# A change to a kernel

A Trainium2 kernel in raw Bass. Each change is traced through the code before it is run; then its result is given, and at the end why.

## The inputs

From the reference program:

~~~python
kernel_name = 'mk_gnn_ffn_d4_gnn_r8_067c78'
~~~

The reference program's inputs, by name, type and shape:

~~~text
x: float32 [1250, 512]
src: int32 [40000]
dst: int32 [40000]
L0_gnn_W_l: float32 [512, 512]
L0_gnn_W_r: float32 [512, 512]
L0_gnn_b: float32 [512]
L0_ffn_Wg: float32 [512, 8]
L0_ffn_bg: float32 [8]
L0_ffn_W1: float32 [8, 512, 256]
L0_ffn_b1: float32 [8, 256]
L0_ffn_W2: float32 [8, 256, 512]
L0_ffn_b2: float32 [8, 512]
L0_ffn_Ws1: float32 [512, 256]
L0_ffn_bs1: float32 [256]
L0_ffn_Ws2: float32 [256, 512]
L0_ffn_bs2: float32 [512]
L1_gnn_alpha: float32 []
L1_gnn_W: float32 [512, 512]
L1_gnn_b: float32 [512]
L1_ffn_gate_w: float32 [1, 512, 8]
L1_ffn_experts: float32 [8, 512, 512]
L2_gnn_W_qkv: float32 [1536, 512]
L2_gnn_b_qkv: float32 [1536]
L2_gnn_W_ff: float32 [512, 512]
L2_gnn_b_ff: float32 [512]
L2_ffn_gfc1_w: float32 [512, 512]
L2_ffn_gfc1_b: float32 [512]
L2_ffn_gfc2_w: float32 [8, 512]
L2_ffn_gfc2_b: float32 [8]
L2_ffn_W1: float32 [256, 512]
L2_ffn_b1: float32 [256]
L2_ffn_W2: float32 [512, 256]
L2_ffn_b2: float32 [512]
L2_ffn_ln_g: float32 [512]
L2_ffn_ln_b: float32 [512]
L2_ffn_tv_W1: float32 [8, 256, 512]
L2_ffn_tv_b1: float32 [8, 256]
L2_ffn_tv_W2: float32 [8, 512, 256]
L2_ffn_tv_b2: float32 [8, 512]
L2_ffn_tv_ln_g: float32 [8, 512]
L2_ffn_tv_ln_b: float32 [8, 512]
L3_gnn_wc: float32 [512, 512]
L3_gnn_wn: float32 [512, 512]
L3_gnn_bias: float32 [512]
L3_ffn_router_w: float32 [512, 8]
L3_ffn_router_b: float32 [8]
L3_ffn_gate_up_proj: float32 [8, 512, 2048]
L3_ffn_gate_up_proj_bias: float32 [8, 2048]
L3_ffn_down_proj: float32 [8, 1024, 512]
L3_ffn_down_proj_bias: float32 [8, 512]
~~~

## The kernel

This version passes the check below. Parts that the changes do not touch are left out, as marked.

~~~python
import numpy as np
import concourse.bass as bass
from concourse import mybir
from concourse.alu_op_type import AluOpType as ALU
from contextlib import ExitStack
F32, F16, I32 = mybir.dt.float32, mybir.dt.float16, mybir.dt.int32
ACT = mybir.ActivationFunctionType
AX = mybir.AxisListType
N, D, E = 1250, 512, 8
P, NT = 125, 10
KD = D // 128
EDGES = 40000
# ... lines 13 to 15 left out
class Kernel:
    def __init__(self, nc, dram):
        self.nc, self.d, self.ctx = nc, dram, ExitStack()
        self.layer_sems = None
    def sb(self, name, shape, dt=F32, ctx=None):
        return (ctx or self.ctx).enter_context(self.nc.sbuf_tensor(name, shape, dt))
    def ps(self, name, shape, ctx):
        return ctx.enter_context(self.nc.psum_tensor(name, shape, F32))
    def sem(self, name):
        if self.layer_sems is None:
            return self.ctx.enter_context(self.nc.semaphore(name))
        self.layer_sems.append(self.nc.alloc_semaphore(name))
        return self.layer_sems[-1]
# ... lines 29 to 35 left out
def build_adjacency(k):
    nc, d = k.nc, k.d
    with ExitStack() as ctx:
# ... lines 39 to 44 left out
        iota = k.sb("iota", [P, N], F16, ctx)
# ... lines 46 to 65 left out
        def _(pool):
            nc.gpsimd.memset(k.ident[:], 0.0)
            pool.drain()
            nc.gpsimd.affine_select(out=k.ident[:], in_=k.ident[:], compare_op=ALU.not_equal, fill=1.0, base=0,
                                    pattern=[[-1, 128]], channel_multiplier=1).then_inc(ident_ok, 1)
            nc.gpsimd.memset(one[:], 1.0).then_inc(iota_ok, 1)
            nc.gpsimd.iota(iota[:], pattern=[[1, N]], base=0, channel_multiplier=0,
                           allow_small_or_imprecise_dtypes=True).then_inc(iota_ok, 1)
# ... lines 74 to 112 left out
        def _(pe):
# ... lines 114 to 128 left out
            with pe.Fori(0, G // 2) as gg:
                for u in range(2):
# ... lines 131 to 133 left out
                    with pe.Fori(first, end) as t:
                        i = pe.snap(item, min_val=0, max_val=G * NT)
                        half = pe.snap(i % 2)
# ... lines 137 to 150 left out
        def _(dve):
# ... lines 152 to 169 left out
            dve.sem_inc(acc_free, 2)
            dve.sem_inc(acc_ok, 4)
            dve.sem_inc(group_done, 1)
# ... lines 173 to 183 left out
            with dve.Fori(0, G // 2) as gg:
                for u in range(2):
# ... lines 186 to 190 left out
                    with dve.Fori(first, end) as t:
                        i = dve.snap(item, min_val=0, max_val=G * NT)
                        half = dve.snap(i % 2)
                        dve.wait_ge(acc_ok, i + 5)
                        nc.vector.tensor_tensor(k.adj[:, bass.ds(t, 1), :], k.adj[:, bass.ds(t, 1), :],
                                                acc[:, bass.ds(half, 1), 0:N], ALU.add).then_inc(acc_free, 1)
                        dve.reg_add(item, item, 1)
                        dve.drain()
def tile_cols(t):
    return slice(t * P, (t + 1) * P)
class Norm:
    def __init__(self, k, name, ctx):
# ... lines 203 to 208 left out
        self.var_ok, self.std_ok, self.y_ok, self.yT_ps, self.yT_ok = k.norm_sems
        self.layer, self.base = k.norms, k.norms * NT
        k.norms += 1
    def vector(self, dve):
# ... lines 213 to 223 left out
        with dve.Fori(0, NT) as t:
            nc.vector.tensor_scalar(k.y[:, bass.ds(t, 1), :], k.x[:, bass.ds(t, 1), :],
                                    self.mean_var[:, bass.ds(t, 1), 0], self.rstd[:, bass.ds(t, 1), 0],
                                    ALU.subtract, ALU.mult).then_inc(self.y_ok, 1)
        dve.drain()
    def scalar(self, act):
# ... lines 230 to 232 left out
        for t in range(NT):
            act.wait_ge(self.yT_ps, self.base + t + 1)
            nc.scalar.copy(k.yT[:, :, tile_cols(t)],
                           k.bank[:, 6 + t % 2, 0:KD * P].rearrange("p (f n) -> p f n", f=KD)).then_inc(self.yT_ok, 1)
    def tensor(self, pe):
        nc, k = self.k.nc, self.k
        for t in range(NT):
            pe.wait_ge(self.y_ok, self.base + t + 1)
            if t >= 2:
                pe.wait_ge(self.yT_ok, self.base + t - 1)
# ... lines 243 to 246 left out
def graph_layer(k, name, kind):
    nc, d = k.nc, k.d
    first = kind == "sage"
    with ExitStack() as ctx:
        norm = Norm(k, name, ctx)
# ... lines 252 to 258 left out
        w_in, adjT_ps, adjT_ok, z_ps, z_ok, own_ps, own_ok, pre_ok, sum_ps, h_ok, gate_ok, done = k.graph_sems
        base, own_base, w_base = k.graphs * NT, k.graphs_own * NT, k.graphs * 48
# ... lines 261 to 268 left out
        def _(sp):
            if kind == "sum":
                sp.dma_start(k.adj[:], k.adj_saved).then_inc(k.adj_in, 16)
            sp.dma_start(w_agg[:], d[weights[0]].rearrange("(f p) n -> p f n", p=128)).then_inc(w_in, 16)
            if w_self is not None:
                sp.dma_start(w_self[:], d[weights[1]].rearrange("(f p) n -> p f n", p=128)).then_inc(w_in, 16)
            else:
                sp.dma_start(alpha[:], d["L1_gnn_alpha"].partition_broadcast(P)).then_inc(w_in, 16)
            sp.dma_start(bias[:], d[weights[2]].partition_broadcast(P)).then_inc(w_in, 16)
        @block.tensor
        def _(pe):
# ... lines 280 to 289 left out
            pe.wait_ge(w_in, w_base + 48)
            if first:
                pe.wait_ge(adjT_ok, NT)
            for t in range(NT):
                pe.wait_ge(norm.yT_ok, norm.base + t + 1)
                if t >= 2:
                    pe.wait_ge(z_ok, base + t - 1)
# ... lines 297 to 300 left out
            for t in range(NT):
# ... lines 302 to 308 left out
                pe.wait_ge(z_ok, base + NT)
                if kind == "sum" and t == 0:
                    pe.wait_ge(k.adj_in, 16)
                if t >= 2:
                    pe.wait_ge(h_ok, base + t - 1)
# ... lines 314 to 318 left out
        def _(act):
            if first:
                for s in range(NT):
# ... lines 322 to 325 left out
                    nc.scalar.copy(k.adjT[:, s, 8 * P:N], k.bank[0:P, b + 2, 0:2 * P]).then_inc(adjT_ok, 1)
            norm.scalar(act)
            for t in range(NT):
                act.wait_ge(z_ps, base + t + 1)
                nc.scalar.copy(k.z[0:P, t, :], k.bank[0:P, t % 2, :]).then_inc(z_ok, 1)
            for t in range(NT):
                if w_self is not None:
# ... lines 333 to 335 left out
                    nc.scalar.copy(own[:, t % 2, :], k.bank[0:P, 4 + t % 2, :]).then_inc(own_ok, 1)
# ... lines 337 to 340 left out
        def _(dve):
# ... lines 342 to 344 left out
            dve.wait_ge(w_in, w_base + 48)
# ... lines 346 to 356 left out
            for t in range(NT):
                dve.wait_ge(sum_ps, base + t + 1)
                if w_self is not None:
                    dve.wait_ge(own_ok, own_base + t + 1)
                    nc.vector.scalar_tensor_tensor(out=h[:], in0=k.bank[0:P, 2 + t % 2, :], scalar=scale[:, t, :],
                                                   in1=own[:, t % 2, :], op0=ALU.mult, op1=ALU.add).then_inc(h_ok, 1)
                    dve.wait_ge(h_ok, base + t + 1)
# ... lines 364 to 369 left out
                else:
                    nc.vector.scalar_tensor_tensor(out=h[:], in0=k.bank[0:P, 2 + t % 2, :], scalar=scale[:, t, :],
                                                   in1=bias[:], op0=ALU.mult, op1=ALU.add).then_inc(h_ok, 1)
                    dve.wait_ge(h_ok, base + t + 1)
# ... lines 374 to 377 left out
                dve.wait_ge(done, base + t + 1)
class Router:
    def __init__(self, k, name, w_gate, b_gate, ctx, extra=0):
# ... lines 381 to 386 left out
        self.share = k.sb(f"{name}_share", [P, NT, E + extra], F32, ctx)
# ... lines 388 to 390 left out
        self.above, self.equal = (spare[:, i * table:(i + 1) * table].rearrange("p (t e o) -> p t e o", t=NT, e=E)
                                  for i in range(2))
# ... lines 393 to 396 left out
        self.turn = k.routers
# ... lines 398 to 401 left out
    def gpsimd(self, pool):
# ... lines 403 to 405 left out
        nc.gpsimd.affine_select(out=self.earlier[:], in_=self.earlier[:], compare_op=ALU.is_gt, fill=0.0, base=0,
                                pattern=[[1, E], [-1, E]], channel_multiplier=0).then_inc(self.earlier_ok, 1)
    def tensor_logits(self, pe, norm):
        nc, k = self.k.nc, self.k
        pe.wait_ge(self.gate_in, 32 * self.turn + 32)
        pe.wait_ge(norm.yT_ok, norm.base + NT)
# ... lines 412 to 416 left out
    def scalar_exp(self, act):
        act.wait_ge(self.shift_ok, self.turn + 1)
        self.k.nc.scalar.activation(self.logit[:], self.logit[:], ACT.Exp).then_inc(self.exp_ok, 1)
    def vector(self, dve, chosen_ok=None):
        nc, k, wide = self.k.nc, self.k, [P, NT, E, E]
        dve.wait_ge(self.logit_ps, self.turn + 1)
        dve.wait_ge(self.gate_in, 32 * self.turn + 32)
        dve.wait_ge(self.earlier_ok, self.turn + 1)
# ... lines 425 to 434 left out
        nc.vector.tensor_tensor(self.logit[:], self.logit[:], self.best[:].unsqueeze(2).broadcast_to([P, NT, E]),
                                ALU.subtract).then_inc(self.shift_ok, 1)
# ... lines 437 to 443 left out
        dve.wait_ge(self.exp_ok, self.turn + 1)
# ... lines 445 to 456 left out
        dve.sem_inc(self.share_ok, 1)
    def tensor_shares(self, pe):
        nc, k = self.k.nc, self.k
        pe.wait_ge(self.share_ok, self.turn + 1)
# ... lines 461 to 464 left out
    def scalar_shares(self, act):
        nc, k = self.k.nc, self.k
        act.wait_ge(self.shareT_ps, self.turn + 1)
        nc.scalar.copy(self.shareT[:, 0:8 * P].rearrange("p (b n) -> p b n", b=2), k.bank[0:E + self.extra, 4:6, 0:4 * P])
        nc.scalar.copy(self.shareT[:, 8 * P:N], k.bank[0:E + self.extra, 6, 0:2 * P]).then_inc(self.shareT_ok, 1)
TOKENS = [(0, 417), (417, 417), (834, N - 834)]
def routed_layer(k, name, kind):
# ... lines 472 to 475 left out
    with ExitStack() as ctx:
        norm = Norm(k, name, ctx)
# ... lines 478 to 485 left out
        if gated:
# ... lines 487 to 490 left out
            half = k.sb(f"{name}_half", [128, 2, 417], F32, ctx)
        else:
            hT = k.z[:].rearrange("p t d -> p (t d)")[:, 0:FH * N].rearrange("p (f n) -> p f n", f=FH)
        w1_in = [k.sem(f"{name}_w1_in{u}") for u in range(2)]
        w2_in = [k.sem(f"{name}_w2_in{u}") for u in range(2)]
        b_in, first_done = k.sem(f"{name}_b_in"), k.sem(f"{name}_first_done")
        first_ps, hidden_ok = k.sem(f"{name}_first_ps"), k.sem(f"{name}_hidden_ok")
        out_ps, out_used, bias_ok, sig_ok = (k.sem(f"{name}_{s}") for s in ("out_ps", "out_used", "bias_ok", "sig_ok"))
        added = k.sem(f"{name}_added")
# ... lines 500 to 505 left out
        def _(sp):
# ... lines 507 to 513 left out
            for e in range(2):
                sp.dma_start(w1[:, e], src1[:, e]).then_inc(w1_in[e], 16)
                if e == 0:
                    sp.dma_start(b1[:, 0:E], d["L3_ffn_gate_up_proj_bias_P" if gated else "L0_ffn_b1_P"]).then_inc(b_in, 16)
                    sp.dma_start(b2[0:E], d["L3_ffn_down_proj_bias" if gated else "L0_ffn_b2"]).then_inc(b_in, 16)
                    if not gated:
                        sp.dma_start(b1[:, E:E + 1], d["L0_ffn_bs1_P"]).then_inc(b_in, 16)
                        sp.dma_start(b2[E:E + 1], d["L0_ffn_bs2"].unsqueeze(0)).then_inc(b_in, 16)
                sp.dma_start(w2[:, e], src2[:, e]).then_inc(w2_in[e], 16)
            with sp.Fori(1, E // 2) as h:
                for u in range(2):
# ... lines 525 to 527 left out
                    sp.wait_ge(out_ps, (e - 1) * NT)
                    sp.dma_start(w2[:, u:u + 1], src2[:, bass.ds(e, 1)]).then_inc(w2_in[u], 16)
            if not gated:
                sp.wait_ge(first_done, E - 1)
                sp.dma_start(w1[:, 0], view1(d["L0_ffn_Ws1"])).then_inc(w1_in[0], 16)
                sp.wait_ge(out_ps, (E - 1) * NT)
# ... lines 534 to 538 left out
        def _(pe):
            norm.tensor(pe)
            router.tensor_logits(pe, norm)
            def expert(e, turn, u):
                pe.wait_ge(w1_in[u], turn * 16 + 16)
                for n in range(STEPS):
                    f, (c0, cn) = n // 3, TOKENS[n % 3]
                    pe.wait_ge(hidden_ok, e * STEPS + n + 1)
                    for part in range(2 if gated else 1):
                        b = n % RING1 * (2 if gated else 1) + part
                        for kk in range(KD):
                            col = (part * FH + f) * 128
                            last = nc.tensor.matmul(k.bank[:, b, 0:cn], w1[:, u, kk, col:col + 128],
                                                    k.yT[:, kk, c0:c0 + cn], start=(kk == 0), stop=(kk == KD - 1))
                    last.then_inc(first_ps, 1)
                pe.wait_ge(hidden_ok, (e + 1) * STEPS + RING1)
                pe.wait_ge(w2_in[u], turn * 16 + 16)
                pe.sem_inc(first_done, 1)
                for t in range(NT):
                    pe.wait_ge(out_used, e * NT + t + 1)
                    for f in range(FH):
                        last = nc.tensor.matmul(k.bank[0:P, 4 + (t + 2 * u) % 4, :],
                                                hT[:, f, tile_cols(t)], w2[:, u, f, :],
                                                start=(f == 0), stop=(f == FH - 1))
                    last.then_inc(out_ps, 1)
            with pe.Fori(0, E // 2) as h:
                for u in range(2):
                    expert(h * 2 + u, h, u)
            if not gated:
                expert(E, E // 2, 0)
            pe.wait_ge(out_used, RING2 + (E + extra) * NT)
            router.tensor_shares(pe)
            pe.wait_ge(router.shareT_ok, router.turn + 1)
            pe.wait_ge(b_in, 32 if gated else 64)
            for t in range(NT):
                if t >= 2:
                    pe.wait_ge(added, t - 1)
                nc.tensor.matmul(k.bank[0:P, t % 2, :], router.shareT[:, tile_cols(t)], b2[:],
                                 start=True, stop=True).then_inc(out_ps, 1)
        @block.scalar
        def _(act):
            norm.scalar(act)
# ... lines 581 to 584 left out
            def expert(e, u):
                act.drain()
                bias = b1_gate if gated else b1
                nc.scalar.copy(b1_now[:, u:u + 1, 0:FH], bias[:, bass.ds(e, 1), :])
                act.drain()
                for n in range(STEPS):
                    f, (c0, cn) = n // 3, TOKENS[n % 3]
                    act.wait_ge(first_ps, e * STEPS + n + 1)
                    if gated:
                        nc.scalar.activation(sig[:, n % 2, 0:cn], k.bank[:, n % 2 * 2, 0:cn], ACT.Sigmoid,
                                             bias=b1_now[:, u, f:f + 1], scale=1.702).then_inc(sig_ok, 1)
                    else:
                        nc.scalar.activation(hT[:, f, c0:c0 + cn], k.bank[:, n % 3, 0:cn], ACT.Relu,
                                             bias=b1_now[:, u, f:f + 1]).then_inc(hidden_ok, 1)
            with act.Fori(0, E // 2) as h:
                for u in range(2):
                    expert(h * 2 + u, u)
            if not gated:
                expert(E, 0)
            router.scalar_shares(act)
        @block.vector
        def _(dve):
            norm.vector(dve)
            router.vector(dve)
            if gated:
                dve.wait_ge(b_in, 32)
                nc.vector.tensor_scalar(b1_gate[:], b1[:, :, 0:FH], 1.702, None, ALU.mult)
                nc.vector.tensor_scalar(b1_up[:], b1[:, :, FH:FIN], 1.0, None, ALU.add)
                dve.drain()
                dve.sem_inc(bias_ok, 1)
            dve.sem_inc(hidden_ok, RING1)
            dve.sem_inc(out_used, RING2)
            def expert(e, u):
                if gated:
                    for n in range(STEPS):
                        f, (c0, cn) = n // 3, TOKENS[n % 3]
                        dve.wait_ge(sig_ok, e * STEPS + n + 1)
                        nc.vector.scalar_tensor_tensor(out=half[:, n % 2, 0:cn], in0=k.bank[:, n % 2 * 2, 0:cn],
                                                       scalar=b1[:, bass.ds(e, 1), f], in1=sig[:, n % 2, 0:cn],
                                                       op0=ALU.add, op1=ALU.mult)
                        dve.drain()
                        nc.vector.scalar_tensor_tensor(out=hT[:, f, c0:c0 + cn], in0=k.bank[:, n % 2 * 2 + 1, 0:cn],
                                                       scalar=b1_up[:, bass.ds(e, 1), f], in1=half[:, n % 2, 0:cn],
                                                       op0=ALU.add, op1=ALU.mult).then_inc(hidden_ok, 1)
                dve.drain()
                for t in range(NT):
                    dve.wait_ge(out_ps, e * NT + t + 1)
                    nc.vector.scalar_tensor_tensor(out=k.x[:, t, :], in0=k.bank[0:P, 4 + (t + 2 * u) % 4, :],
                                                   scalar=router.share[:, t, bass.ds(e, 1)], in1=k.x[:, t, :],
                                                   op0=ALU.mult, op1=ALU.add).then_inc(out_used, 1)
            with dve.Fori(0, E // 2) as h:
                for u in range(2):
                    expert(h * 2 + u, u)
            if not gated:
                expert(E, 0)
            dve.drain()
            for t in range(NT):
# ... lines 642 to 647 stand in the diff
        norm = Norm(k, name, ctx)
        w_gate = k.sb(f"{name}_w_gate", [128, KD, E], F32, ctx)
        ones = k.sb(f"{name}_ones", [P, P], F32, ctx)
# ... lines 651 to 689 stand in the diff
            pe.wait_ge(gate_in, 16)
            pe.wait_ge(norm.yT_ok, norm.base + NT)
            for t in range(NT):
                for f in range(KD):
                    last = nc.tensor.matmul(k.bank[0:P, 5, t * E:(t + 1) * E], k.yT[:, f, tile_cols(t)], w_gate[:, f, :],
                                            start=(f == 0), stop=(f == KD - 1))
            last.then_inc(gate_ps, 1)
            pe.wait_ge(ones_ok, 1)
            with pe.Fori(0, SINKHORN) as i:
                pe.wait_ge(scaled, i + 1)
                nc.tensor.matmul(k.bank[0:P, 4, 0:NT * E], ones[:], gate[:].rearrange("p t e -> p (t e)"),
                                 start=True, stop=True).then_inc(col_ps, 1)
            pe.wait_ge(scaled, SINKHORN + 1)
            for t in range(NT):
                last = nc.tensor.transpose(k.bank[0:E, t // 4, (t % 4) * P:(t % 4 + 1) * P], gate[:, t, :],
                                           k.ident[0:P, 0:P])
            last.then_inc(gateT_ps, 1)
            pe.wait_ge(taken_ok, 1)
# ... lines 708 to 724 stand in the diff
            dve.wait_ge(gate_ps, 1)
            nc.vector.tensor_scalar(gate[:], k.bank[0:P, 5, 0:NT * E].rearrange("p (t e) -> p t e", t=NT), 1e-10, None,
                                    ALU.max).then_inc(scaled, 1)
            with dve.Fori(0, SINKHORN) as i:
                dve.wait_ge(col_ps, i + 1)
                nc.vector.tensor_reduce(col[:], k.bank[0:P, 4, 0:NT * E].rearrange("p (t e) -> p e t", t=NT), AX.X, ALU.add)
                dve.drain()
                nc.vector.reciprocal(col[:], col[:])
                dve.drain()
                nc.vector.tensor_tensor(gate[:], gate[:], col[:].unsqueeze(1).broadcast_to([P, NT, E]), ALU.mult)
                dve.drain()
                nc.vector.tensor_reduce(row[:], gate[:], AX.X, ALU.add)
                dve.drain()
                nc.vector.reciprocal(row[:], row[:])
                dve.drain()
                nc.vector.tensor_tensor(gate[:], gate[:], row[:].unsqueeze(2).broadcast_to([P, NT, E]),
                                        ALU.mult).then_inc(scaled, 1)
            dve.wait_ge(gateT_ps, 1)
            for c0, b, cn in ((0, 0, 4 * P), (4 * P, 1, 4 * P), (8 * P, 2, 2 * P)):
                nc.vector.tensor_copy(gateT[:, c0:c0 + cn], k.bank[0:E, b, 0:cn])
                nc.vector.tensor_copy(left[:, c0:c0 + cn], k.bank[0:E, b, 0:cn])
            dve.drain()
            with dve.Fori(0, (TOP - 1) // 8) as i:
                nc.vector.max(top[:], left[:])
                dve.drain()
                nc.vector.match_replace(left[:], top[:], left[:], -1.0)
                dve.drain()
            nc.vector.max(top[:], left[:])
            dve.drain()
            least = top[:, (TOP - 1) % 8:(TOP - 1) % 8 + 1]
            nc.vector.tensor_scalar(equal[:], gateT[:], least, None, ALU.is_equal)
            nc.vector.tensor_scalar(left[:], gateT[:], least, None, ALU.is_gt)
            dve.drain()
            nc.vector.tensor_reduce(above[:, 0:1], left[:], AX.X, ALU.add)
            dve.wait_ge(ones_ok, 1)
            nc.vector.tensor_tensor_scan(count[:], equal[:], zeros[:], 0.0, ALU.add, ALU.add)
            dve.drain()
            nc.vector.tensor_scalar(above[:, 1:2], above[:, 0:1], -1.0, float(TOP), ALU.mult, ALU.add)
            dve.drain()
# ... lines 764 to 772 stand in the diff
            dve.drain()
            nc.vector.tensor_scalar(row[:], row[:], 1.0, None, ALU.add)
            nc.vector.tensor_tensor(share[:], share[:], taken[:], ALU.mult)
            dve.drain()
# ... lines 777 to 793 stand in the diff
def attention_layer(k, name):
    nc, d = k.nc, k.d
    PAIRS, STEPS = HEADS // 2, 2 * NT
    with ExitStack() as ctx:
        norm = Norm(k, name, ctx)
        qT = k.sb(f"{name}_qT", [128, PAIRS, N], F32, ctx)
        kT = k.sb(f"{name}_kT", [128, PAIRS, N], F32, ctx)
        v = k.sb(f"{name}_v", [P, NT, D], F32, ctx)
        work = k.sb(f"{name}_work", [128, KD * 3 * D], F32, ctx)
        w_qkv = work[:].rearrange("p (f n) -> p f n", f=KD)
        prob = work[0:P, 0:2 * N].rearrange("p (b n) -> p b n", b=2)
        probT = work[0:P, 2 * N:4 * N].rearrange("p (b s n) -> p b s n", b=2, s=NT)
        w_ff = qT[:].rearrange("p h n -> p (h n)")[:, 0:KD * D].rearrange("p (f n) -> p f n", f=KD)
        q_now = k.sb(f"{name}_q_now", [128, 2, N], F32, ctx)
        b_v = k.sb(f"{name}_b_v", [P, D], F32, ctx)
        b_ff = k.sb(f"{name}_b_ff", [P, D], F32, ctx)
        b_qk = k.sb(f"{name}_b_qk", [128, 12], F32, ctx)
        low = k.sb(f"{name}_low", [P, 2, 3], F32, ctx)
        den_now = k.sb(f"{name}_den_now", [P, 4, 1], F32, ctx)
        den = k.sb(f"{name}_den", [P, HEADS, NT], F32, ctx)
        msg = k.y
        spare = k.y[:].rearrange("p t d -> p (t d)")
        w_in, b_in, spilled, b_ok = (k.sem(f"{name}_{s}") for s in ("w_in", "b_in", "spilled", "b_ok"))
        floor_ok, ln_ok, mask_ok = (k.sem(f"{name}_{s}") for s in ("floor_ok", "ln_ok", "mask_ok"))
        qk_ps, qk_ok, v_ps, v_ok = (k.sem(f"{name}_{s}") for s in ("qk_ps", "qk_ok", "v_ps", "v_ok"))
        q_ok, score_ps, part_ok, prob_ok = (k.sem(f"{name}_{s}") for s in ("q_ok", "score_ps", "part_ok", "prob_ok"))
        probT_ps, probT_a, probT_v = (k.sem(f"{name}_{s}") for s in ("probT_ps", "probT_a", "probT_v"))
        pv_ps, pv_ok, msg_ok, msgT_ps, msgT_ok, ff_in, ff_ps, ff_ok = (
            k.sem(f"{name}_{s}") for s in ("pv_ps", "pv_ok", "msg_ok", "msgT_ps", "msgT_ok", "ff_in", "ff_ps", "ff_ok"))
        seen = k.sem(f"{name}_seen")
        block = ctx.enter_context(nc.Block())
        @block.sync
        def _(sp):
            sp.dma_start(k.adj_saved, k.adj[:]).then_inc(spilled, 16)
            sp.dma_start(w_qkv, d["L2_gnn_W_qkv_T"].rearrange("(f p) n -> p f n", p=128)).then_inc(w_in, 16)
            sp.dma_start(b_qk[:], d["L2_gnn_b_qkv_P"].rearrange("p a f -> p (a f)")).then_inc(b_in, 16)
            sp.dma_start(b_v[:], d["L2_gnn_b_qkv"][2 * D:3 * D].partition_broadcast(P)).then_inc(b_in, 16)
# ... lines 831 to 834 left out
        def _(pool):
# ... lines 836 to 838 left out
            for u in range(2):
                rows = slice(DH * u, DH * (u + 1))
                nc.gpsimd.tensor_copy(q_now[rows, u, :], qT[rows, 0, :]).then_inc(q_ok, 1)
            with pool.Fori(1, PAIRS) as pair:
                for u in range(2):
                    rows = slice(DH * u, DH * (u + 1))
                    pool.drain()
                    pool.wait_ge(score_ps, (pair * STEPS - NT + NT * u) * 3)
                    pool.sem_inc(seen, 1)
                    nc.gpsimd.tensor_copy(q_now[rows, u, :], qT[rows, bass.ds(pair, 1), :]).then_inc(q_ok, 1)
        @block.tensor
        def _(pe):
            norm.tensor(pe)
            pe.wait_ge(w_in, 16)
            pe.wait_ge(norm.yT_ok, norm.base + NT)
            for n in range(24):
# ... lines 855 to 857 left out
                for f in range(KD):
                    last = nc.tensor.matmul(k.bank[:, n % 3, 0:cn], w_qkv[:, f, n // 3 * 128:(n // 3 + 1) * 128],
                                            k.yT[:, f, c0:c0 + cn], start=(f == 0), stop=(f == KD - 1))
                last.then_inc(qk_ps, 1)
            for t in range(NT):
                if t >= 2:
                    pe.wait_ge(v_ok, t - 1)
                for f in range(KD):
                    last = nc.tensor.matmul(k.bank[0:P, 3 + t % 2, :], k.yT[:, f, tile_cols(t)], w_qkv[:, f, 2 * D:3 * D],
# ... lines 867 to 870 left out
            def scores(pair, n):
                if n % NT == 0:
                    pe.wait_ge(q_ok, pair * 2 + n // NT + 1)
                for c, (c0, cn) in enumerate(TOKENS):
                    i = 3 * n + c
                    pe.wait_ge(part_ok, pair * STEPS * 3 + i + 1)
                    nc.tensor.matmul(k.bank[0:P, i % SCORE_RING, 0:cn], q_now[:, n // NT, tile_cols(n % NT)],
# ... lines 878 to 893 left out
            def values(pair, n):
# ... lines 895 to 960 left out
        def _(dve):
            norm.vector(dve)
            dve.wait_ge(b_in, 48)
            nc.vector.tensor_scalar(b_qk[:, 0:PAIRS], b_qk[:, 0:PAIRS], -DH ** -0.5, None, ALU.mult).then_inc(b_ok, 1)
            dve.wait_ge(spilled, 16)
            dve.wait_ge(norm.yT_ps, norm.base + NT)
# ... lines 967 to 969 left out
            def values(t):
# ... lines 971 to 986 left out
            dve.sem_inc(part_ok, SCORE_RING)
            dve.sem_inc(pv_ok, 1)
            def minima(pair, n):
                for c, (c0, cn) in enumerate(TOKENS):
                    i = 3 * n + c
                    dve.wait_ge(score_ps, pair * STEPS * 3 + i + 1)
                    dve.sem_inc(seen, 1)
# ... lines 994 to 998 left out
                    dve.sem_inc(part_ok, 1)
# ... lines 1000 to 1004 left out
            def sums(pair, n):
# ... lines 1006 to 1022 left out
            for t in range(NT):
                row = msg[:, t, :].rearrange("p (h c) -> p h c", h=HEADS)
                nc.vector.tensor_tensor(row, row, den[:, :, t:t + 1].broadcast_to([P, HEADS, DH]),
                                        ALU.mult).then_inc(msg_ok, 1)
# ... lines 1027 to 1033 left out
def merged_layer(k, name):
    nc, d = k.nc, k.d
    TABLE = KD * F2
    with ExitStack() as ctx:
        norm = Norm(k, name, ctx)
# ... lines 1039 to 1049 left out
        rows = k.sb(f"{name}_rows", [E + 1, 3, D], F32, ctx)
# ... lines 1051 to 1063 left out
        w_in, small_in, tv_in = k.sem(f"{name}_w_in"), k.sem(f"{name}_small_in"), [k.sem(f"{name}_tv_in{u}") for u in range(2)]
        coef_ok, gate_ps, gate_ok, mean_ok, g_ps, g_ok = (
            k.sem(f"{name}_{s}") for s in ("coef_ok", "gate_ps", "gate_ok", "mean_ok", "g_ps", "g_ok"))
        merged, coef8_ok, w1_ok, w2_ok, norm_ps = (
            k.sem(f"{name}_{s}") for s in ("merged", "coef8_ok", "w1_ok", "w2_ok", "norm_ps"))
        h_ps, h_ok, out_ps, out_used, var_ok, std_ok = (
            k.sem(f"{name}_{s}") for s in ("h_ps", "h_ok", "out_ps", "out_used", "res_var_ok", "res_std_ok"))
# ... lines 1071 to 1074 left out
        def _(sp):
            sp.dma_start(w_g1[:], d["L2_ffn_gfc1_w_T"].rearrange("(f p) n -> p f n", p=128)).then_inc(w_in, 16)
            sp.dma_start(w_g2[:], d["L2_ffn_gfc2_w_T"].rearrange("(f p) n -> p f n", p=128)).then_inc(w_in, 16)
            sp.dma_start(w1[:], d["L2_ffn_W1_T"].rearrange("(f p) n -> p f n", p=128)).then_inc(w_in, 16)
            sp.dma_start(w2[:], d["L2_ffn_W2_T"].rearrange("(f p) n -> p f n", p=128)).then_inc(w_in, 16)
            sp.dma_start(b_g1[:], d["L2_ffn_gfc1_b_P"].rearrange("p a f -> p (a f)")).then_inc(small_in, 16)
            sp.dma_start(b_g2[:], d["L2_ffn_gfc2_b"].partition_broadcast(128)).then_inc(small_in, 16)
            sp.dma_start(b_g2_col[:], d["L2_ffn_gfc2_b"].unsqueeze(1)).then_inc(small_in, 16)
            sp.dma_start(b1[:], d["L2_ffn_b1_P"].rearrange("p a f -> p (a f)")).then_inc(small_in, 16)
            sp.dma_start(tv_b1[:], d["L2_ffn_tv_b1_P"]).then_inc(small_in, 16)
            for i, (tables, shared) in enumerate((("tv_b2", "b2"), ("tv_ln_g", "ln_g"), ("tv_ln_b", "ln_b"))):
                sp.dma_start(rows[0:E, i, :], d[f"L2_ffn_{tables}"]).then_inc(small_in, 16)
                sp.dma_start(rows[E:E + 1, i, :], d[f"L2_ffn_{shared}"].unsqueeze(0)).then_inc(small_in, 16)
# ... lines 1088 to 1100 left out
        def _(pe):
# ... lines 1102 to 1107 left out
            pe.wait_ge(w_in, 64)
            pe.wait_ge(norm.yT_ok, norm.base + NT)
# ... lines 1110 to 1135 left out
            for t in range(NT):
                if t >= 4:
                    pe.wait_ge(out_used, t - 3)
# ... lines 1139 to 1142 left out
                last.then_inc(out_ps, 1)
        @block.scalar
        def _(act):
# ... lines 1146 to 1155 left out
            act.sem_inc(gate_ok, 1)
# ... lines 1157 to 1165 left out
        def _(dve):
# ... lines 1167 to 1174 left out
            nc.vector.tensor_copy(mean_wide[:], mean_h[:].unsqueeze(2).broadcast_to([128, KD, 128])).then_inc(mean_ok, 1)
# ... lines 1176 to 1180 left out
            dve.wait_ge(w_in, 64)
            for e in range(E):
                dve.wait_ge(tv_in[e % 2], 32 * (e // 2 + 1))
                nc.vector.scalar_tensor_tensor(out=w1[:], in0=tv1[:, e % 2], scalar=g[:, e:e + 1], in1=w1[:],
                                               op0=ALU.mult, op1=ALU.add).then_inc(merged, 1)
                nc.vector.scalar_tensor_tensor(out=b1[:], in0=tv_b1[:, e, :], scalar=g[:, e:e + 1], in1=b1[:],
                                               op0=ALU.mult, op1=ALU.add)
                if e == E - 1:
                    dve.drain()
                    dve.sem_inc(w1_ok, 1)
                nc.vector.scalar_tensor_tensor(out=w2[:], in0=tv2[:, e % 2], scalar=g[:, e:e + 1], in1=w2[:],
                                               op0=ALU.mult, op1=ALU.add).then_inc(merged, 1)
                dve.drain()
            dve.sem_inc(w2_ok, 1)
            for t in range(NT):
                dve.wait_ge(out_ps, t + 1)
                nc.vector.tensor_tensor(res[:, t, :], k.y[:, t, :], k.bank[0:P, 4 + t % 4, :], ALU.add).then_inc(out_used, 1)
                dve.wait_ge(out_used, t + 1)
# ... lines 1199 to 1215 left out
SLOTS = 128
ITEMS = (2 * N + E * (SLOTS - 1)) // SLOTS
class Dispatch:
    def __init__(self, k, name, ctx):
        self.k = k
        wide = [P, NT, E]
        self.before = k.sb(f"{name}_before", [P, P], F32, ctx)
# ... lines 1223 to 1233 left out
        self.rows = k.sb(f"{name}_list_rows", [ITEMS + 2, SLOTS, 2], F32, ctx)
        self.nodes = k.sb(f"{name}_nodes", [SLOTS, ITEMS + 2], I32, ctx)
        self.shares = k.sb(f"{name}_shares", [SLOTS, ITEMS + 2], F32, ctx)
        (self.const_ok, self.chosen_ok, self.count_ps, self.slots_ok, self.cleared, self.listed, self.list_in,
         self.list_ps, self.list_ok) = (
            k.sem(f"{name}_{s}") for s in ("const_ok", "chosen_ok", "count_ps", "slots_ok", "cleared", "listed",
                                           "list_in", "list_ps", "list_ok"))
    def gpsimd_constants(self, pool):
# ... lines 1242 to 1246 left out
        nc.gpsimd.affine_select(out=self.before[:], in_=self.before[:], compare_op=ALU.is_gt, fill=0.0, base=0,
                                pattern=[[1, P]], channel_multiplier=-1)
        nc.gpsimd.iota(self.rows[:, :, 0], pattern=[[1, SLOTS]], base=N, channel_multiplier=0,
                       allow_small_or_imprecise_dtypes=True)
        for kth in range(2):
            nc.gpsimd.iota(self.pair[:, kth, :, 0], pattern=[[P, NT]], base=0, channel_multiplier=1,
                           allow_small_or_imprecise_dtypes=True)
        pool.drain()
        pool.sem_inc(self.const_ok, 1)
        nc.gpsimd.dma_start(k.slot_list.rearrange("(i s) a -> i s a", s=SLOTS), self.rows[:]).then_inc(self.cleared, 16)
    def gpsimd_list(self, pool):
# ... lines 1258 to 1266 left out
        nc.gpsimd.dma_start(self.rows[:], k.slot_list.rearrange("(i s) a -> i s a", s=SLOTS)).then_inc(self.list_in, 16)
# ... lines 1268 to 1274 left out
    def tensor_list(self, pe):
# ... lines 1276 to 1280 left out
        last.then_inc(self.list_ps, 1)
    def vector_slots(self, dve, chosen, share, earlier, scratch):
# ... lines 1283 to 1323 left out
        dve.sem_inc(self.slots_ok, 1)
    def vector_list(self, dve):
        nc, k = self.k.nc, self.k
        dve.wait_ge(self.list_ps, 1)
# ... lines 1328 to 1331 left out
    def range(self, eng, e):
        first = eng.value_load(self.first_item[0:1, bass.ds(e, 1)], min_val=0, max_val=ITEMS - 1)
        end = eng.value_load(self.first_item[0:1, bass.ds(e + 1, 1)], min_val=1, max_val=ITEMS)
        return first, end
def top_two_layer(k, name):
# ... lines 1337 to 1339 left out
    with ExitStack() as ctx:
        norm = Norm(k, name, ctx)
# ... lines 1342 to 1347 left out
        rows = k.sb(f"{name}_rows", [SLOTS, D], F32, ctx)
        rowsT = k.sb(f"{name}_rowsT", [128, KD, SLOTS], F32, ctx)
# ... lines 1350 to 1356 left out
        y_out, spare_out, x_out, w_in, b_in, b2_in, out_done = (
            k.sem(f"{name}_{s}") for s in ("y_out", "spare_out", "x_out", "w_in", "b_in", "b2_in", "out_done"))
        rows_in, rows_ps, rowsT_ok, seen, items_done = (
            k.sem(f"{name}_{s}") for s in ("rows_in", "rows_ps", "rowsT_ok", "seen", "items_done"))
        gate_ps, up_ps, gate_ok, sig_ok, hid_ok, hT_ps, hT_ok = (
            k.sem(f"{name}_{s}") for s in ("gate_ps", "up_ps", "gate_ok", "sig_ok", "hid_ok", "hT_ps", "hT_ok"))
        out_ok, out_free, summed, bias_ps, bias_added = (
            k.sem(f"{name}_{s}") for s in ("out_ok", "out_free", "summed", "bias_ps", "bias_added"))
# ... lines 1365 to 1398 left out
        def _(pool):
# ... lines 1400 to 1420 left out
            with pool.Fori(0, E) as e:
                first, end = disp.range(pool, e)
                with pool.Fori(first, end) as i:
# ... lines 1424 to 1432 left out
                    nc.gpsimd.indirect_dma_start(
                        k.sums, bass.IndirectOffsetOnAxis(ap=now_out[:], axis=0), out[:], None,
                        compute_op=ALU.add).then_inc(summed, 16)
# ... lines 1436 to 1441 left out
        def _(pe):
# ... lines 1443 to 1454 left out
            def transpose(bank, parts):
                for f in range(KD):
                    last = nc.tensor.transpose(k.bank[:, bank, f * SLOTS:(f + 1) * SLOTS], parts[:, f * 128:(f + 1) * 128],
                                               k.ident[:])
                return last
# ... lines 1460 to 1462 left out
            def expert(e, u):
                first, end = disp.range(pe, e)
                pe.wait_ge(w_in, e * 32 + 32)
                pe.sem_inc(seen, 1)
                with pe.Fori(first, end) as i:
                    pe.wait_ge(rowsT_ok, i + 1)
                    for b in range(2):
                        for part, done in ((0, gate_ps), (1, up_ps)):
                            for f in range(KD):
                                last = nc.tensor.matmul(k.bank[:, 2 * b + part, :], rowsT[:, f, :],
                                                        w1[:, u, f, part * H + b * 512:part * H + (b + 1) * 512],
                                                        start=(f == 0), stop=(f == KD - 1))
                            last.then_inc(done, 1)
                    pe.wait_ge(hid_ok, i * 2 + 1)
                    transpose(4, hid[:, 0, :]).then_inc(hT_ps, 1)
                    pe.wait_ge(rows_in, i * 16 + 32)
                    transpose(6, rows).then_inc(rows_ps, 1)
                    pe.wait_ge(hT_ok, i * 2 + 1)
                    pe.wait_ge(out_ok, i + 1)
                    for f in range(KD):
                        nc.tensor.matmul(k.bank[:, 7, :], hT[:, f, :], w2[:, u, f, :], start=(f == 0), stop=False)
                        if f == KD - 2:
                            pe.wait_ge(hid_ok, i * 2 + 2)
                            transpose(5, hid[:, 1, :]).then_inc(hT_ps, 1)
                    pe.wait_ge(hT_ok, i * 2 + 2)
                    for f in range(KD, FH):
                        last = nc.tensor.matmul(k.bank[:, 7, :], hT[:, f, :], w2[:, u, f, :], start=False,
                                                stop=(f == FH - 1))
                    last.then_inc(items_done, 1)
# ... lines 1492 to 1517 left out
        def _(dve):
# ... lines 1519 to 1528 left out
            def expert(e, u):
                first, end = disp.range(dve, e)
                dve.wait_ge(b_in, e * 16 + 16)
                dve.sem_inc(seen, 1)
                with dve.Fori(first, end) as i:
                    for b in range(2):
                        dve.wait_ge(gate_ps, i * 2 + b + 1)
                        nc.vector.tensor_tensor(gate[:, b, :], k.bank[:, 2 * b, :], b1[:, u, b * 512:(b + 1) * 512],
                                                ALU.add).then_inc(gate_ok, 1)
                        dve.wait_ge(sig_ok, i * 2 + b + 1)
                        nc.vector.tensor_tensor(gate[:, b, :], gate[:, b, :], sig[:, b, :], ALU.mult)
                        dve.wait_ge(up_ps, i * 2 + b + 1)
                        nc.vector.scalar_tensor_tensor(out=hid[:, b, :], in0=k.bank[:, 2 * b + 1, :], scalar=1.0,
                                                       in1=b1[:, u, H + b * 512:H + (b + 1) * 512],
                                                       op0=ALU.add, op1=ALU.add)
                        dve.drain()
                        nc.vector.tensor_tensor(hid[:, b, :], hid[:, b, :], gate[:, b, :], ALU.mult).then_inc(hid_ok, 1)
                    dve.wait_ge(items_done, i + 1)
                    dve.wait_ge(out_free, i + 1)
                    nc.vector.tensor_scalar(out[:], k.bank[:, 7, :], disp.shares[:, bass.ds(i, 1)], None,
                                            ALU.mult).then_inc(out_ok, 1)
                    dve.drain()
# ... lines 1551 to 1562 left out
def program(nc, dram, stop=8):
    k = Kernel(nc, dram)
    with k.ctx:
        k.x = k.sb("x", [P, NT, D])
        k.ident = k.sb("ident", [128, 128])
# ... lines 1568 to 1570 left out
        k.y_rows = nc.dram_tensor("y_rows", (N + SLOTS, D), F32, kind="Internal").ap()
        k.sums = nc.dram_tensor("sums", (N + SLOTS, D), F32, kind="Internal").ap()
# ... lines 1573 to 1582 left out
        k.yT = k.sb("yT", [128, KD, N])
# ... lines 1584 to 1586 left out
        k.bank = k.ps("bank", [128, 8, 512], k.ctx)
# ... lines 1588 to 1616 left out
def laid_out(inputs):
# ... lines 1618 to 1622 left out
    for n in ('L0_ffn_b1', 'L0_ffn_bs1', 'L2_gnn_b_qkv', 'L2_ffn_gfc1_b', 'L2_ffn_b1', 'L2_ffn_tv_b1'):
        b = np.asarray(inputs[n])
        rows = b.reshape(-1, b.shape[-1] // 128, 128)
# ... lines 1626 to 1638 left out
~~~

## The check

Each version is built for the chip and then run in the instruction-level simulator with its race detector on. The run must end, and the outputs must be finite and agree with the reference within bounds. A version can fail by a data race, a semaphore race, a deadlock, NaN or inf, wrong values, a read of memory that it has not written, or a refusal by the build. The simulator fills memory that was never written with NaN and refuses most reads of bytes that still belong to an earlier tile. The race detector takes semaphore waits and drains, with what follows from them, as order. Queue order serves between TensorE's matmuls and transposes, except in the row-tile case below; on another engine it does not order a compute instruction's write after an earlier compute instruction's read, whatever the distance. It also counts as data races, when nothing orders them, two engines on one PSUM bank and 32-partition quadrant, reads included; two matmuls from different row tiles of one tiling mode into one bank and quadrant; and two Pool instructions in which different Q7 cores both read or both write the same 16 partitions, the cores being counted from each operand's start partition. A wait on an engine's compute instruction covers its earlier compute instructions. Most reads of SBUF or PSUM bytes last written under another tensor's name are refused, padding included.

## Change 1, to the kernel above

~~~diff
--- before.py
+++ after.py
@@ -642,6 +642,7 @@
                 dve.wait_ge(out_ps, (E + extra) * NT + t + 1)
                 nc.vector.tensor_tensor(k.x[:, t, :], k.x[:, t, :], k.bank[0:P, t % 2, :], ALU.add).then_inc(added, 1)
 SINKHORN, TOP = 8, N // E
+HALF = TOP // 2
 def balanced_layer(k, name):
     nc, d = k.nc, k.d
     with ExitStack() as ctx:
@@ -651,39 +652,75 @@
         gate = k.sb(f"{name}_gate", [P, NT, E], F32, ctx)
         col = k.sb(f"{name}_col", [P, E], F32, ctx)
         row = k.sb(f"{name}_row", [P, NT], F32, ctx)
-        gateT = k.sb(f"{name}_gateT", [E, N], F32, ctx)
-        left = k.sb(f"{name}_left", [E, N], F32, ctx)
         top = k.sb(f"{name}_top", [E, 8], F32, ctx)
         zeros = k.sb(f"{name}_zeros", [E, N], F32, ctx)
-        equal = k.sb(f"{name}_equal", [E, N], F32, ctx)
-        count = k.sb(f"{name}_count", [E, N], F32, ctx)
+        gateT, left, equal, count = (k.yT[0:E, i, :] for i in range(4))
+        y_flat, yT_flat = k.y[:].rearrange("p t d -> p (t d)"), k.yT[:].rearrange("p f n -> p (f n)")
+        hot = [(y_flat[:, e * NT * HALF:(e + 1) * NT * HALF] if e < 6 else
+                yT_flat[0:P, (e - 4) * NT * HALF:(e - 3) * NT * HALF]).rearrange("p (t s) -> p t s", t=NT)
+               for e in range(E)]
+        rows = [k.y[0:HALF, i, :] if i < NT else yT_flat[0:HALF, (i - NT) * D:(i - NT + 1) * D] for i in range(2 * E)]
         above = k.sb(f"{name}_above", [E, 2], F32, ctx)
         taken = k.sb(f"{name}_taken", [P, NT, E], F32, ctx)
         share = k.sb(f"{name}_share", [P, NT, E], F32, ctx)
-        w = k.sb(f"{name}_w", [128, 2, KD, D], F32, ctx)
+        w = k.sb(f"{name}_w", [128, E, KD, D], F32, ctx)
+        iota = k.sb(f"{name}_iota", [P, HALF], F32, ctx)
+        node_id = k.sb(f"{name}_node_id", [P, NT], F32, ctx)
+        place = k.sb(f"{name}_place", [P, NT, E], F32, ctx)
+        values = k.sb(f"{name}_values", [P, NT, E, 4], F32, ctx)
+        nodes = k.sb(f"{name}_nodes", [HALF, 2 * E], I32, ctx)
+        shares = k.sb(f"{name}_shares", [HALF, 2 * E], F32, ctx)
+        rowsT = k.sb(f"{name}_rowsT", [128, 2, KD, HALF], F32, ctx)
+        out = k.sb(f"{name}_out", [HALF, 4, D], F32, ctx)
         gate_in, gate_ps, scaled = k.sem(f"{name}_gate_in"), k.sem(f"{name}_gate_ps"), k.sem(f"{name}_scaled")
         col_ps, gateT_ps, taken_ok = k.sem(f"{name}_col_ps"), k.sem(f"{name}_gateT_ps"), k.sem(f"{name}_taken_ok")
-        taken_ps, out_ps, out_used = k.sem(f"{name}_taken_ps"), k.sem(f"{name}_out_ps"), k.sem(f"{name}_out_used")
-        ones_ok, w_in = k.sem(f"{name}_ones_ok"), [k.sem(f"{name}_w_in{u}") for u in range(2)]
+        taken_ps, ones_ok, w_in = (k.sem(f"{name}_{s}") for s in ("taken_ps", "ones_ok", "w_in"))
+        y_out, x_out, hot_ok, list_ps, list_ok = (k.sem(f"{name}_{s}") for s in ("y_out", "x_out", "hot_ok", "list_ps", "list_ok"))
+        rows_in = [k.sem(f"{name}_rows_in{e}") for e in range(E)]
+        rows_ps, rowsT_ok, out_ps, out_ok, summed, x_back = (
+            k.sem(f"{name}_{s}") for s in ("rows_ps", "rowsT_ok", "out_ps", "out_ok", "summed", "x_back"))
         block = ctx.enter_context(nc.Block())
         src = d["L1_ffn_experts"].rearrange("e (f p) n -> p e f n", p=128)
         @block.sync
         def _(sp):
             sp.dma_start(w_gate[:], d["L1_ffn_gate_w"].rearrange("h (f p) e -> p (h f) e", p=128)).then_inc(gate_in, 16)
-            for e in range(2):
-                sp.dma_start(w[:, e], src[:, e]).then_inc(w_in[e], 16)
-            with sp.Fori(1, E // 2) as h:
-                for u in range(2):
-                    e = h * 2 + u
-                    sp.wait_ge(out_ps, (e - 1) * NT)
-                    sp.dma_start(w[:, u:u + 1], src[:, bass.ds(e, 1)]).then_inc(w_in[u], 16)
+            sp.dma_start(w[:], src).then_inc(w_in, 16)
+            sp.dma_start(k.sums[0:N].rearrange("(t p) d -> p t d", p=P), k.x[:]).then_inc(x_out, 16)
+            sp.wait_ge(norm.y_ok, norm.base + NT)
+            sp.dma_start(k.y_rows[0:N].rearrange("(t p) d -> p t d", p=P), k.y[:]).then_inc(y_out, 16)
+            sp.wait_ge(x_out, 16)
+            sp.wait_ge(summed, 2 * E * 16)
+            sp.dma_start(k.x[:], k.sums[0:N].rearrange("(t p) d -> p t d", p=P)).then_inc(x_back, 16)
+            sp.wait_ge(x_back, 16)
         @block.gpsimd
         def _(pool):
             nc.gpsimd.memset(ones[:], 1.0)
+            nc.gpsimd.iota(iota[:], pattern=[[1, HALF]], base=1, channel_multiplier=0,
+                           allow_small_or_imprecise_dtypes=True)
+            nc.gpsimd.iota(node_id[:], pattern=[[P, NT]], base=0, channel_multiplier=1,
+                           allow_small_or_imprecise_dtypes=True)
             nc.gpsimd.memset(zeros[:], 0.0).then_inc(ones_ok, 1)
+            pool.wait_ge(y_out, 16)
+            pool.wait_ge(list_ok, 1)
+            for i in range(2 * E):
+                nc.gpsimd.indirect_dma_start(rows[i], None, k.y_rows[0:N],
+                                             bass.IndirectOffsetOnAxis(ap=nodes[:, i:i + 1], axis=0)).then_inc(rows_in[i // 2], 16)
+            pool.wait_ge(x_out, 16)
+            for i in range(2 * E):
+                if i and i % 2 == 0:
+                    pool.wait_ge(summed, i * 16)
+                pool.wait_ge(out_ok, i + 1)
+                nc.gpsimd.indirect_dma_start(k.sums[0:N], bass.IndirectOffsetOnAxis(ap=nodes[:, i:i + 1], axis=0),
+                                             out[:, i % 4, :], None, compute_op=ALU.add).then_inc(summed, 16)
         @block.scalar
         def _(act):
             norm.scalar(act)
+            for i in range(2 * E):
+                act.wait_ge(rows_ps, i + 1)
+                if i >= 2:
+                    act.wait_ge(out_ps, i - 1)
+                nc.scalar.copy(rowsT[:, i % 2, :, :],
+                               k.bank[:, i % 2, 0:KD * HALF].rearrange("p (f n) -> p f n", f=KD)).then_inc(rowsT_ok, 1)
         @block.tensor
         def _(pe):
             norm.tensor(pe)
@@ -708,17 +745,32 @@
             for t in range(NT):
                 last = nc.tensor.transpose(k.bank[0:P, 4, t * E:(t + 1) * E], gateT[:, tile_cols(t)], k.ident[0:E, 0:E])
             last.then_inc(taken_ps, 1)
-            def expert(e, turn, u):
-                pe.wait_ge(w_in[u], turn * 16 + 16)
+            for e in range(E):
+                pe.wait_ge(hot_ok, e + 1)
                 for t in range(NT):
-                    pe.wait_ge(out_used, e * NT + t + 1)
-                    for f in range(KD):
-                        last = nc.tensor.matmul(k.bank[0:P, (t + 2 * u) % 4, :], k.yT[:, f, tile_cols(t)], w[:, u, f, :],
-                                                start=(f == 0), stop=(f == KD - 1))
-                    last.then_inc(out_ps, 1)
-            with pe.Fori(0, E // 2) as h:
-                for u in range(2):
-                    expert(h * 2 + u, h, u)
+                    last = nc.tensor.matmul(k.bank[0:HALF, 5, e * 4:(e + 1) * 4], hot[e][:, t, :], values[:, t, e, :],
+                                            start=(t == 0), stop=(t == NT - 1))
+            last.then_inc(list_ps, 1)
+            def transpose_rows(i):
+                pe.wait_ge(rows_in[i // 2], 32)
+                if i >= 2:
+                    pe.wait_ge(rowsT_ok, i - 1)
+                for f in range(KD):
+                    last = nc.tensor.transpose(k.bank[:, i % 2, f * HALF:(f + 1) * HALF], rows[i][:, f * 128:(f + 1) * 128],
+                                               k.ident[0:HALF, 0:HALF])
+                last.then_inc(rows_ps, 1)
+            transpose_rows(0)
+            pe.wait_ge(w_in, 16)
+            for i in range(2 * E):
+                if i + 1 < 2 * E:
+                    transpose_rows(i + 1)
+                pe.wait_ge(rowsT_ok, i + 1)
+                if i >= 2:
+                    pe.wait_ge(out_ok, i - 1)
+                for f in range(KD):
+                    last = nc.tensor.matmul(k.bank[0:HALF, 2 + i % 2, :], rowsT[:, i % 2, f, :], w[:, i // 2, f, :],
+                                            start=(f == 0), stop=(f == KD - 1))
+                last.then_inc(out_ps, 1)
         @block.vector
         def _(dve):
             norm.vector(dve)
@@ -764,9 +816,15 @@
             nc.vector.scalar_tensor_tensor(out=count[:], in0=count[:], scalar=above[:, 1:2], in1=equal[:],
                                            op0=ALU.is_le, op1=ALU.mult)
             dve.drain()
-            nc.vector.tensor_tensor(gateT[:], count[:], left[:], ALU.add).then_inc(taken_ok, 1)
+            nc.vector.tensor_tensor(gateT[:], count[:], left[:], ALU.add)
+            dve.drain()
+            nc.vector.tensor_tensor_scan(count[:], gateT[:], zeros[:], 0.0, ALU.add, ALU.add)
+            dve.drain()
+            nc.vector.tensor_tensor(gateT[:], gateT[:], count[:], ALU.mult).then_inc(taken_ok, 1)
             dve.wait_ge(taken_ps, 1)
-            nc.vector.tensor_copy(taken[:], k.bank[0:P, 4, 0:NT * E].rearrange("p (t e) -> p t e", t=NT))
+            nc.vector.tensor_copy(place[:], k.bank[0:P, 4, 0:NT * E].rearrange("p (t e) -> p t e", t=NT))
+            dve.drain()
+            nc.vector.tensor_scalar(taken[:], place[:], 0.0, None, ALU.is_gt)
             dve.drain()
             nc.vector.tensor_reduce(row[:], taken[:], AX.X, ALU.add)
             nc.vector.tensor_scalar(share[:], gate[:], 0.5, None, ALU.is_gt)
@@ -777,17 +835,35 @@
             nc.vector.reciprocal(row[:], row[:])
             dve.drain()
             nc.vector.tensor_tensor(share[:], share[:], row[:].unsqueeze(2).broadcast_to([P, NT, E]), ALU.mult)
-            dve.sem_inc(out_used, 4)
-            def expert(e, u):
-                dve.drain()
-                for t in range(NT):
-                    dve.wait_ge(out_ps, e * NT + t + 1)
-                    nc.vector.scalar_tensor_tensor(out=k.x[:, t, :], in0=k.bank[0:P, (t + 2 * u) % 4, :],
-                                                   scalar=share[:, t, bass.ds(e, 1)], in1=k.x[:, t, :],
-                                                   op0=ALU.mult, op1=ALU.add).then_inc(out_used, 1)
-            with dve.Fori(0, E // 2) as h:
-                for u in range(2):
-                    expert(h * 2 + u, u)
+            nc.vector.tensor_scalar(values[:, :, :, 1], place[:], float(HALF), None, ALU.is_gt)
+            dve.drain()
+            nc.vector.tensor_tensor(values[:, :, :, 0], taken[:], values[:, :, :, 1], ALU.subtract)
+            nc.vector.scalar_tensor_tensor(out=place[:], in0=values[:, :, :, 1], scalar=float(-HALF), in1=place[:],
+                                           op0=ALU.mult, op1=ALU.add)
+            dve.wait_ge(y_out, 16)
+            dve.drain()
+            for half in range(2):
+                nc.vector.tensor_tensor(values[:, :, :, 2 + half], values[:, :, :, half], share[:], ALU.mult)
+            dve.drain()
+            for half in range(2):
+                nc.vector.tensor_tensor(values[:, :, :, half], values[:, :, :, half],
+                                        node_id[:].unsqueeze(2).broadcast_to([P, NT, E]), ALU.mult)
+            dve.drain()
+            for e in range(E):
+                nc.vector.tensor_tensor(hot[e], place[:, :, e:e + 1].broadcast_to([P, NT, HALF]),
+                                        iota[:].unsqueeze(1).broadcast_to([P, NT, HALF]), ALU.is_equal).then_inc(hot_ok, 1)
+            dve.wait_ge(list_ps, 1)
+            lists = k.bank[0:HALF, 5, 0:4 * E].rearrange("s (e c h) -> s e c h", e=E, c=2)
+            nc.vector.tensor_copy(nodes[:].rearrange("s (e h) -> s e h", e=E), lists[:, :, 0, :])
+            nc.vector.tensor_copy(shares[:].rearrange("s (e h) -> s e h", e=E), lists[:, :, 1, :])
+            dve.drain()
+            dve.sem_inc(list_ok, 1)
+            for i in range(2 * E):
+                dve.wait_ge(out_ps, i + 1)
+                if i >= 4:
+                    dve.wait_ge(summed, (i // 2 - 1) * 32)
+                nc.vector.tensor_scalar(out[:, i % 4, :], k.bank[0:HALF, 2 + i % 2, :], shares[:, i:i + 1], None,
+                                        ALU.mult).then_inc(out_ok, 1)
 HEADS, DH = 8, 64
 SCORE_RING = 5
 PIECES = [(0, 4), (4, 7), (7, 10)]
~~~

### Trace

1. The hunks, in the diff's order.
 - `HALF = TOP // 2`: TOP = 1250 // 8 = 156, so HALF = 78.
 - Buffers: `gateT, left, equal, count` become rows 0–3 of `k.yT[0:8]`. `hot` and `rows` are views of `k.y` and `k.yT`. `w` holds all 8 experts. New tiles are `iota, node_id, place, values, nodes, shares, rowsT, out`.
 - SP: one `w` load, x copied to `k.sums`, y copied to `k.y_rows`, and x read back at the end.
 - Pool: two iotas, 16 gathers, 16 accumulating scatters.
 - ACT: copies bank 0/1 into `rowsT`.
 - PE: list matmuls into bank 5, row transposes into banks 0/1, expert matmuls into banks 2/3.
 - DVE: slot numbers, one-hots, lists, scaled outputs.

2. Extents. `hot[0..5]` use y columns 0..4680 of 5120. `hot[6]` is yT columns 1560..2340 and `hot[7]` 2340..3120, of 5000. `rows[0..9]` are y[0:78, i], and `rows[10..15]` are yT columns 0..3072. All are in range.

3. Space. `w` grows from 16384 to 65536 bytes per partition, and four 5000-byte tiles go. The new tiles are 312+40+320+1280+64+64+2496+8192 = 12768. With the remaining tiles the layer holds about 85 KB beside its Norm. `attention_layer` holds 20000+20000+20480+24576+10000+4096, about 99 KB, beside its Norm on the same `k` tensors, and it fits. The smaller layer therefore fits too. There are 28 semaphores here, against about 32 in attention.

4. Does writing `gateT` into yT clash with earlier users of yT? The DVE copies follow `dve.wait_ge(gateT_ps, 1)`. PE reaches that only after the logit matmuls that read yT, and those followed `norm.yT_ok`, so ACT's writes are finished too. Every name is a view of `k.yT`, so the bytes are read under the tensor that wrote them.

5. Slot numbers. `gateT` becomes the 0/1 choice; a drain; an inclusive scan into `count`; a drain; the product, which gives 1..156 for chosen nodes and 0 elsewhere. PE transposes this into bank 4 and DVE waits on `taken_ps`. Is the count always 156? `least` is top[:, 155 % 8 = 3] after 19 replacement rounds. Strictly greater values plus the first (156 − above) equal ones make exactly 156, so each half list of 78 is full with distinct nodes.

6. `values`. Column 1 is place > 78, and column 0 is taken − column 1. `place` then loses 78 where column 1 holds. The drain before it separates that overwrite from the read of `place`. The next drain precedes columns 2/3 (times share), and another precedes the in-place multiply by `node_id`. All four columns are written before PE reads them. `node_id` and `iota` come from Pool before `ones_ok`, which DVE waited on before its scan; that wait covers earlier Pool instructions. Node id 125t + p agrees with the `(t p)` layout.

7. `hot` overwrites y. Who still reads y? The DMA to `y_rows` is closed by `dve.wait_ge(y_out, 16)`, and PE's norm transposes finished before `gate_ps`. `hot[6]` and `hot[7]` cover `left` and `equal`, whose last DVE reads were drained. PE's reads of `gateT` (columns 0..1250) do not overlap them.

8. List matmuls: K = 125, M = 78, N = 4, bank 5, columns 4e..4e+4. Groups run one after another on disjoint columns, so a later start clearing the bank's bits harms no open group. DVE's earlier read of bank 5 is before `scaled`. Ids to 1249 times one-hots give exact integers. Under `(e c h)`, c=0 gives nodes and c=1 gives shares, at index 2e+h, which agrees with `w[:, i // 2]`.

9. Gathers overwrite `hot` and `gateT` regions. Pool waits on `y_out` and `list_ok`. The latter follows `list_ps` and DVE's drain, so PE has read every `hot`. The two gathers of expert e share `rows_in[e]`, and PE waits for the full 32. The Trainium skill's DMA page says that with two DMAs in flight on one semaphore, the second's early completions can fill the first's count; 32 is the sum of both.

10. Ring, i = 0: transpose 0 goes to bank 0, transpose 1 to bank 1, ACT copies row 0, and matmul 0 goes to bank 2. At i = 1, transpose 2 needs `rowsT_ok` ≥ 1, and bank 0 has been read. At i = 2 the matmul needs `out_ok` ≥ 1, so bank 2 has been read. ACT's copy 2 into slot 0 needs `out_ps` ≥ 1, so matmul 0 has read it. At i = 15 no further transpose is issued, the matmul needs `out_ok` ≥ 14, and ACT's copy 15 needed `out_ps` ≥ 14. No cycle arises.

11. `out`: i = 4 waits `summed` ≥ 32. Pool issues scatter 2 only after `pool.wait_ge(summed, 32)`, so 32 can only mean scatters 0 and 1. i = 5 also waits for 32, i = 7 for 64, i = 15 for 192 (scatters 0..11, while the slot was used by 11). Pool needs `out_ok` ≥ i + 1, and DVE runs up to four ahead; both sides progress.

12. Can two accumulates collide? Scatters 2e and 2e+1 may be in flight together. The DMA page warns that accumulates on the same bytes lose one write. Step 5 gives disjoint nodes within an expert, and the pair wait separates experts, so no byte is shared. A detector that took all of `k.sums[0:N]` as each scatter's footprint would object; nothing printed shows that it does.

13. `k.sums` is filled by `x_out`, which Pool waits on before scattering. SP waits `summed` ≥ 256 and `x_out` before writing `k.x`, then waits `x_back`. DVE's norm reads of x precede `y_ok`, which SP waited on. Removed waits: `out_used` went with the old expert matmuls, whose banks it guarded, and `w_in[u]` and SP's `out_ps` wait went with the reloaded weight slots; `w` is now written once and PE waits `w_in` ≥ 16.

14. Legality. Pool touches no PSUM. The I32 node list is cast by DVE from PSUM into SBUF. PE operands all start at partition 0, so no differing row tiles arise. The `w` load makes 4096 runs of 2 KiB, 256 per engine, far under the descriptor limit. The SP copies cast nothing as far as printed; the line declaring `k.y` is left out.

15. Weighing: no printed line shows a failure. The riskiest access is the pair of unordered accumulating scatters, closed by the distinct slot numbers and by `pool.wait_ge(summed, i * 16)`. The forecast is a pass, with a reported data race on `k.sums` as the main alternative.

Verdict before the run: it passes the check (chance of passing: 77 in 100).

### Result

The version passed the check.

## Why change 1 passed

A near version failed with a semaphore race:

~~~text
SemaphoreRace: PE (I-3407) waits for semaphore $157 l1_ffn_rows_in >= 16, which can be met by Pool (I-2994) (incremented it to 16) and also by Pool (I-3039) (incremented it to 256): on hardware the wait may pass after either.
~~~

From that version to this one:

~~~diff
--- before.py
+++ after.py
@@ -672,11 +672,12 @@
         shares = k.sb(f"{name}_shares", [HALF, 2 * E], F32, ctx)
         rowsT = k.sb(f"{name}_rowsT", [128, 2, KD, HALF], F32, ctx)
-        out = k.sb(f"{name}_out", [HALF, 2, D], F32, ctx)
+        out = k.sb(f"{name}_out", [HALF, 4, D], F32, ctx)
         gate_in, gate_ps, scaled = k.sem(f"{name}_gate_in"), k.sem(f"{name}_gate_ps"), k.sem(f"{name}_scaled")
         col_ps, gateT_ps, taken_ok = k.sem(f"{name}_col_ps"), k.sem(f"{name}_gateT_ps"), k.sem(f"{name}_taken_ok")
         taken_ps, ones_ok, w_in = (k.sem(f"{name}_{s}") for s in ("taken_ps", "ones_ok", "w_in"))
         y_out, x_out, hot_ok, list_ps, list_ok = (k.sem(f"{name}_{s}") for s in ("y_out", "x_out", "hot_ok", "list_ps", "list_ok"))
-        rows_in, rows_ps, rowsT_ok, out_ps, out_ok, summed, x_back = (
-            k.sem(f"{name}_{s}") for s in ("rows_in", "rows_ps", "rowsT_ok", "out_ps", "out_ok", "summed", "x_back"))
+        rows_in = [k.sem(f"{name}_rows_in{e}") for e in range(E)]
+        rows_ps, rowsT_ok, out_ps, out_ok, summed, x_back = (
+            k.sem(f"{name}_{s}") for s in ("rows_ps", "rowsT_ok", "out_ps", "out_ok", "summed", "x_back"))
         block = ctx.enter_context(nc.Block())
         src = d["L1_ffn_experts"].rearrange("e (f p) n -> p e f n", p=128)
@@ -703,6 +704,6 @@
             pool.wait_ge(list_ok, 1)
             for i in range(2 * E):
-                nc.gpsimd.indirect_dma_start(rows[i], None, k.y_rows,
-                                             bass.IndirectOffsetOnAxis(ap=nodes[:, i:i + 1], axis=0)).then_inc(rows_in, 16)
+                nc.gpsimd.indirect_dma_start(rows[i], None, k.y_rows[0:N],
+                                             bass.IndirectOffsetOnAxis(ap=nodes[:, i:i + 1], axis=0)).then_inc(rows_in[i // 2], 16)
             pool.wait_ge(x_out, 16)
             for i in range(2 * E):
@@ -710,6 +711,6 @@
                     pool.wait_ge(summed, i * 16)
                 pool.wait_ge(out_ok, i + 1)
-                nc.gpsimd.indirect_dma_start(k.sums, bass.IndirectOffsetOnAxis(ap=nodes[:, i:i + 1], axis=0),
-                                             out[:, i % 2, :], None, compute_op=ALU.add).then_inc(summed, 16)
+                nc.gpsimd.indirect_dma_start(k.sums[0:N], bass.IndirectOffsetOnAxis(ap=nodes[:, i:i + 1], axis=0),
+                                             out[:, i % 4, :], None, compute_op=ALU.add).then_inc(summed, 16)
         @block.scalar
         def _(act):
@@ -752,5 +753,5 @@
             last.then_inc(list_ps, 1)
             def transpose_rows(i):
-                pe.wait_ge(rows_in, (i + 1) * 16)
+                pe.wait_ge(rows_in[i // 2], 32)
                 if i >= 2:
                     pe.wait_ge(rowsT_ok, i - 1)
@@ -860,7 +861,7 @@
             for i in range(2 * E):
                 dve.wait_ge(out_ps, i + 1)
-                if i >= 2:
-                    dve.wait_ge(summed, (i - 1) * 16)
-                nc.vector.tensor_scalar(out[:, i % 2, :], k.bank[0:HALF, 2 + i % 2, :], shares[:, i:i + 1], None,
+                if i >= 4:
+                    dve.wait_ge(summed, (i // 2 - 1) * 32)
+                nc.vector.tensor_scalar(out[:, i % 4, :], k.bank[0:HALF, 2 + i % 2, :], shares[:, i:i + 1], None,
                                         ALU.mult).then_inc(out_ok, 1)
 HEADS, DH = 8, 64
~~~

The easiest place to break was the sixteen row gathers, which Pool issues with no wait between them. In the near version all of them incremented one `rows_in`, and PE waited `pe.wait_ge(rows_in, (i + 1) * 16)`. The message says the wait for 16 can be met by Pool (I-2994), which took the semaphore to 16, and also by Pool (I-3039), which took it to 256 = 16 × 16. Likely these are the first and last gathers. The count does not say which gather has landed, so PE could transpose `rows[0]` before its data arrived.

The passing version has `rows_in = [k.sem(f"{name}_rows_in{e}") for e in range(E)]`. Only gathers 2e and 2e+1 increment `rows_in[e]`, and `pe.wait_ge(rows_in[i // 2], 32)` asks for their whole sum, which only both together can reach.

The scatters keep the same form: `pool.wait_ge(summed, i * 16)` at even i lets one pair be in flight, and DVE now waits only on whole pairs, `(i // 2 - 1) * 32`, with four `out` slots. The near version's wait `(i - 1) * 16` asked for odd multiples too; its run stopped at `rows_in`, so that fault is not run.

The rule is in the message, and the DMA skill page gives the chip's reason: two DMAs in flight that share a semaphore can fill each other's count.

The trace in hindsight. The forecast was right. Step 9 decided it: 32 is the sum of both gathers on `rows_in[e]`. Step 11 closes the same risk on `summed`, and step 12 closes the paired accumulates through distinct nodes. One count in step 3 is false: `attention_layer` prints 27 semaphores of its own, not about 32, one fewer than the 28 here, so that comparison does not show that the semaphores fit; the pass does. The pass settles step 12's doubt for the checker: the paired scatters were not reported as a race on `k.sums[0:N]`. It does not settle the chip. Step 14 rests partly on a left-out line, the one declaring `k.y`, as the trace itself says.

To carry over. When a change issues several DMAs without waits between them, check that each wait on their shared semaphore asks for the sum of every increment that can be in flight by then and is not ordered after the increments it counts; otherwise give each group its own semaphore, or let the issuing engine wait between groups, as `pool.wait_ge(summed, i * 16)` does.
